# A change to a kernel

A Trainium2 kernel in raw Bass. Each change is traced through the code before it is run; then its result is given, and at the end why.

## The inputs

From the reference program:

~~~python
kernel_name = 'mk_gnn_resnorm_d2_gnn_r8_3cdf98'
~~~

The reference program's inputs, by name, type and shape:

~~~text
x: float32 [12500, 256]
src: int32 [200000]
dst: int32 [200000]
edge_type_64: int32 [200000]
L0_gnn_query_emb: float32 [256]
L0_gnn_Wq: float32 [256, 256]
L0_gnn_bq: float32 [256]
L0_gnn_Wk: float32 [256, 256]
L0_gnn_bk: float32 [256]
L0_gnn_Wv: float32 [256, 256]
L0_gnn_bv: float32 [256]
L0_gnn_rel_w: float32 [64, 64]
L0_gnn_Wo: float32 [256, 256]
L0_gnn_bo: float32 [256]
L0_gnn_gamma: float32 [256]
L0_gnn_beta: float32 [256]
L1_gnn_W1: float32 [256, 256]
L1_gnn_b1: float32 [256]
L1_gnn_W2: float32 [256, 256]
L1_gnn_b2: float32 [256]
L1_gnn_wa1: float32 [256]
L1_gnn_ba1: float32 [1]
L1_gnn_wa2: float32 [256]
L1_gnn_ba2: float32 [1]
~~~

## The kernel

This version passes the check below. Parts that the changes do not touch are left out, as marked.

~~~python
import concourse.bass as bass
from concourse import mybir
from contextlib import ExitStack
fp32 = mybir.dt.float32
bf16 = mybir.dt.bfloat16
i32 = mybir.dt.int32
u8 = mybir.dt.uint8
ALU = mybir.AluOpType
ACT = mybir.ActivationFunctionType
AX = mybir.AxisListType
P = 128
N = 12500
E = 200000
D = 256
H = 4
DH = D // H
R = 64
NB = -(-N // P)
LAST_ROWS = N - (NB - 1) * P
T = -(-E // P)
U = 4
# ... lines 22 to 26 left out
TG = -(-T // U)
# ... lines 28 to 36 left out
PAIRS = U // 2
IDS = U + PAIRS
X_RING = 6
DEEP = 10
G = -(-(T + NB - 1) // TURN) * V
QUARTER = G // 4
S = G * U
BANKS = -(-S // 512)
C = S // P
# ... lines 46 to 53 left out
PAD_NODE = NB * P - 1
EPS = 1e-5
LOWEST = -1.0e30
assert PIECE == U * DH and PIECE * PIECES == F and S % P == 0 and C * P >= T and PAD_NODE >= N and PAD_NODE < (1 << NODE_BITS) and NB <= P
# ... lines 58 to 69 left out
    def __init__(self, eng, sem, per_loop=0):
        self.eng, self.sem, self.per_loop, self.n, self.turn = eng, sem, per_loop, 0, 0
# ... lines 72 to 88 left out
def split_exactly(pool, step, numbers, parts, rest):
    step(pool.tensor_copy(parts[0], numbers))
    step(pool.tensor_tensor(rest, numbers, parts[0], ALU.subtract))
    step(pool.tensor_copy(parts[1], rest))
    step(pool.tensor_tensor(rest, rest, parts[1], ALU.subtract))
    step(pool.tensor_copy(parts[2], rest))
def early(b, n=2):
    return isinstance(b, int) and b < n
def skewed(eng, stages, step=None):
# ... lines 98 to 118 left out
    at = (g % QUARTER) * U
    return nc.values_load_multi_w_load_instructions(
        places[g // QUARTER * 32:g // QUARTER * 32 + 1, at:at + U], engines=[eng.engine], min_val=0, max_val=NB - 1,
        skip_runtime_bounds_check_because="the merged order of tiles and blocks ends at the last block")[1]
def slots_of(nc, eng, slots, g):
    at = (g % QUARTER) * U
    return nc.values_load_multi_w_load_instructions(
        slots[g // QUARTER * 32:g // QUARTER * 32 + 1, at:at + U], engines=[eng.engine], min_val=0, max_val=RING - 1,
        skip_runtime_bounds_check_because="the numbers were cut to the ring's size")[1]
def gnn_kernel(nc, x, src, dst, edge_type, query, wq, bq, wk, bk, wv, bv, rel_w, wo, bo, gamma, beta,
               w1, b1, w2, b2, wa1, ba1, wa2, ba2, out):
    with ExitStack() as ctx:
        def sb(name, shape, dt=fp32):
            return ctx.enter_context(nc.sbuf_tensor(name, shape, dt))
        def dram(name, shape, dt=fp32):
            return nc.dram_tensor(name, shape, dt, kind="Internal").ap()
        t = {"spent": []}
        t["kv_rows"] = dram("kv_rows", (N, 2 * D))
        t["vk_rows"] = dram("vk_rows", (N, 2 * D))
        t["v_edges"] = dram("v_edges", (G, P, U, D))
        t["xj_rows"] = dram("xj_rows", (N, XW))
        t["what_rows"] = dram("what_rows", (G, 2, IDS, P), bf16)
        t["local0_in"] = dram("local0_in", (P, S))
        t["a1_rows"] = dram("a1_rows", (S, P))
        t["sorted_keys"] = dram("sorted_keys", (1 << LOGN,), i32)
        t["node_tab"] = sb("node_tab", [P, NB * AW])
        t["ident"] = sb("ident", [P, P])
        t["ident_h"] = sb("ident_h", [P, P], bf16)
        t["iota"] = sb("iota", [P, P])
        t["ones"] = sb("ones", [P, P])
        t["ones_h"] = sb("ones_h", [P, P], bf16)
        t["a1_tab"] = sb("a1_tab", [P, NB])
        t["x"], t["src"], t["dst"], t["edge_type"], t["out"] = x, src, dst, edge_type, out
        with ExitStack() as layer0:
            t["other0"] = layer0.enter_context(nc.sbuf_tensor("other0", [P, S], i32))
            t["places0"] = layer0.enter_context(nc.sbuf_tensor("places0", [P, S // 4], i32))
            t["score"] = layer0.enter_context(nc.sbuf_tensor("score", [P, S * H], fp32))
            t["keys"] = [layer0.enter_context(nc.sbuf_tensor(f"keys{u}", [P, F], i32)) for u in range(2)]
            t["two_signs"] = layer0.enter_context(nc.sbuf_tensor("two_signs", [P, 8], fp32))
            t["local0"] = t["keys"][0][:, 0:S].bitcast(fp32)
            project(nc, t, query, wq, bq, wk, bk, wv, bv)
            build_steps(nc, t, 0)
            edge_scores(nc, t, rel_w)
            softmax_numerators(nc, t)
            aggregate(nc, t)
        t["other1"] = sb("other1", [P, S], i32)
        t["local1"] = sb("local1", [P, S])
        t["places1"] = sb("places1", [P, S // 4], i32)
        t["block_hot"] = sb("block_hot", [P, S])
        t["step_id"], t["tile_base"] = sb("step_id", [P, S // 4], i32), sb("tile_base", [P, C])
        t["tile_end1"] = sb("tile_end1", [P, C, 2])
        with ExitStack() as middle:
            t["score"] = middle.enter_context(nc.sbuf_tensor("scratch", [P, 16 * D], fp32))
            build_steps(nc, t, 1)
            update_nodes(nc, t, wo, bo, gamma, beta, w1, b1, w2, b2, wa1, ba1, wa2, ba2)
        attend(nc, t)
        finish(nc, t)
def project(nc, t, query, wq, bq, wk, bk, wv, bv):
    x, tab, ident, ones = t["x"], t["node_tab"], t["ident"], t["ones"]
    with ExitStack() as ctx:
        def sb(name, shape, dt=fp32):
            return ctx.enter_context(nc.sbuf_tensor(name, shape, dt))
        def pb(name, shape):
            return [ctx.enter_context(nc.psum_tensor(f"{name}{u}", shape, fp32)) for u in range(2)]
        def sem(name):
            t["spent"].append(ctx.enter_context(nc.semaphore(name)))
            return t["spent"][-1]
        x_in = [sb(f"x_in{u}", [P, D]) for u in range(4)]
        enh = [sb(f"enh{u}", [P, 2, P]) for u in range(2)]
        kv_out = [sb(f"kv_out{u}", [P, 2 * D]) for u in range(4)]
        w_qkv = sb("w_qkv", [P, 2, 3 * D])
        b_wide = sb("b_wide", [P, 3 * D])
        q_col, q01 = sb("q_col", [P, 2]), sb("q01", [P, 2])
        keys, two_signs = t["keys"], t["two_signs"]
        sign, pbit, pid = sb("sign", [P, 8]), sb("pbit", [P, 8], i32), sb("pid", [P, 1], i32)
        ps_xt, ps_q, ps_kv = pb("ps_xt", [P, 2, P]), pb("ps_node_q", [P, D]), pb("ps_node_kv", [P, 2 * D])
        consts_set, weights_in, biases_in = sem("consts_set"), sem("weights_in"), sem("biases_in")
        x_loaded, kv_stored = [sem(f"x_loaded{u}") for u in range(4)], [sem(f"kv_stored{u}") for u in range(4)]
        xt_ready, enh_ready, kv_done, q_done = sem("xt_ready"), sem("enh_ready"), sem("kv_done"), sem("q_done")
        kv_ready, q_kept, q01_ready, bias_ready = sem("kv_ready"), sem("q_kept"), sem("q01_ready"), sem("bias_ready")
        pool_step, keys_in, pads_set, key_step = sem("pool_step"), sem("keys_in"), sem("pads_set"), sem("key_step")
# ... lines 200 to 205 stand in the diff
            def load(b):
                r = rows_of(b)
                sp.dma_start(x_in[b % 4][0:r, :], x[b * P:b * P + r, :]).then_inc(x_loaded[b % 4], 16)
            load(0)
            with nc.allow_non_contiguous_dma(reason="256 numbers, once"):
                sp.dma_start(q_col[:, :], query.rearrange("(c p) -> p c", p=P)).then_inc(weights_in, 16)
            for n, w in ((1, wk), (2, wv), (0, wq)):
                sp.dma_start(w_qkv[:, :, n * D:(n + 1) * D], w.rearrange("(c p) n -> p c n", p=P)).then_inc(weights_in, 16)
            for b in range(1, 4):
                load(b)
            for n, a in enumerate((bq, bk, bv)):
                sp.dma_start(b_wide[:, n * D:(n + 1) * D], a.partition_broadcast(P)).then_inc(biases_in, 16)
            sp.wait_ge(pads_set, 1)
            for n, a in enumerate((t["src"], t["dst"])):
                sp.dma_start(keys[n][0:even_p, :], a[0:even_p * F].rearrange("(p f) -> p f", f=F)).then_inc(keys_in, 16)
                sp.dma_start(keys[n][even_p:full_p, :], a[even_p * F:full_p * F].rearrange("(p f) -> p f", f=F)).then_inc(keys_in, 16)
                sp.dma_start(keys[n][full_p:full_p + 1, 0:rest],
                             a[full_p * F:E].rearrange("(p f) -> p f", p=1)).then_inc(keys_in, 16)
            for b in range(NB):
# ... lines 225 to 230 stand in the diff
                for half in range(2):
                    sp.dma_start(t["vk_rows"][b * P:b * P + r, half * D:(half + 1) * D],
# ... lines 233 to 238 stand in the diff
            for m, base in ((t["ident"], 0.0), (t["ident_h"], 0.0)):
                step(nc.gpsimd.memset(m[:, :], base))
                step(nc.gpsimd.affine_select(out=m[:, :], in_=m[:, :], compare_op=ALU.not_equal, fill=1.0,
                                             base=0, pattern=[[-1, P]], channel_multiplier=1))
# ... lines 243 to 248 stand in the diff
                                allow_small_or_imprecise_dtypes=True))
            step(nc.gpsimd.iota(pid[:, :], [[1, 1]], base=0, channel_multiplier=1))
            step(nc.gpsimd.memset(t["a1_tab"][:, :], 0.0))
            step(nc.gpsimd.memset(t["ones_h"][:, :], 1.0))
            pool.sem_inc(consts_set, 1)
        @block.scalar
        def _(act):
            act.wait_ge(weights_in, 4 * 16)
            nc.scalar.mul(q01[:, :], q_col[:, :], 0.1).then_inc(q01_ready, 1)
            act.wait_ge(q01_ready, 1)
            for b in range(NB):
                act.wait_ge(xt_ready, b + 1)
                if b >= 2:
                    act.wait_ge(q_done, b - 1)
                for c in range(2):
                    last = nc.scalar.activation(enh[b % 2][:, c, :], ps_xt[b % 2][:, c, :], ACT.Identity, bias=q01[:, c:c + 1])
                last.then_inc(enh_ready, 1)
                if b == 0:
                    act.wait_ge(biases_in, 3 * 16)
                    nc.scalar.mul(b_wide[:, 0:D], b_wide[:, 0:D], float(DH) ** -0.5).then_inc(bias_ready, 1)
        @block.tensor
        def _(pe):
            def transpose(b):
                pe.wait_ge(x_loaded[b % 4], 16 * (b // 4 + 1))
                if b >= 2:
                    pe.wait_ge(enh_ready, b - 1)
                for c in range(2):
                    last = nc.tensor.transpose(ps_xt[b % 2][:, c, :], x_in[b % 4][:, c * P:(c + 1) * P], ident[:, :])
                last.then_inc(xt_ready, 1)
            pe.wait_ge(consts_set, 1)
            transpose(0)
            pe.wait_ge(weights_in, 4 * 16)
            for b in range(NB):
                if b + 1 < NB:
                    transpose(b + 1)
                pe.wait_ge(enh_ready, b + 1)
                if b >= 2:
                    pe.wait_ge(kv_ready, b - 1)
                for c in range(2):
                    last = nc.tensor.matmul(ps_kv[b % 2][:, :], enh[b % 2][:, c, :], w_qkv[:, c, D:3 * D], start=(c == 0), stop=(c == 1))
                last.then_inc(kv_done, 1)
                if b >= 2:
                    pe.wait_ge(q_kept, b - 1)
                for c in range(2):
                    last = nc.tensor.matmul(ps_q[b % 2][:, :], enh[b % 2][:, c, :], w_qkv[:, c, 0:D], start=(c == 0), stop=(c == 1))
                last.then_inc(q_done, 1)
        @block.vector
        def _(dve):
            pair = [keys[0][:, :].bitcast(fp32), keys[1][:, :].bitcast(fp32)]
            def sort():
                step = Serial(dve, key_step)
                dve.wait_ge(keys_in, 6 * 16)
                dve.wait_ge(consts_set, 2)
                dve.tensor_scalar(keys[0][:, :], keys[0][:, :], NODE_BITS, KEY_BIAS, ALU.logical_shift_left, ALU.bitwise_or).then_inc(key_step, 1)
                yield
                dve.wait_ge(key_step, 1)
                dve.tensor_tensor(keys[0][:, :], keys[0][:, :], keys[1][:, :], ALU.bitwise_or).then_inc(key_step, 1)
                yield
                step.n = 2
                for m in range(7):
                    step(dve.tensor_scalar(pbit[:, m:m + 1], pid[:, :], m, 1, ALU.logical_shift_right, ALU.bitwise_and))
                step(dve.tensor_scalar(sign[:, 0:7], pbit[:, 0:7], -2.0, 1.0, ALU.mult, ALU.add))
                step(dve.memset(sign[:, 7:8], 1.0))
                step(dve.tensor_tensor(two_signs[:, 0:7], sign[:, 0:7], sign[:, 1:8], ALU.mult))
                yield
                done, now = step.n, 0
                for k in range(1, FREE + 1):
                    z = pair[now]
                    if k == 1:
                        v = z.rearrange("p (n s w) -> p n s w", s=2, w=2)[:, :, 1, :]
                    elif k < FREE:
                        v = z.rearrange("p (n s w) -> p n s w", s=4, w=1 << (k - 1))[:, :, 1:3, :]
                    else:
                        v = z[:, F // 2:F]
                    dve.wait_ge(key_step, done)
                    dve.tensor_scalar(v, v, -1.0, None, ALU.mult).then_inc(key_step, 1)
                    done += 1
                    yield
                    if k == FREE:
                        dve.wait_ge(key_step, done)
                        dve.tensor_scalar(z, z, sign[:, 0:1], None, ALU.mult).then_inc(key_step, 1)
                        done += 1
                        yield
                    for j in range(k - 1, -1, -1):
                        a, b = (v.rearrange("p (n two d) -> p n two d", two=2, d=1 << j) for v in (pair[now], pair[1 - now]))
                        dve.wait_ge(key_step, done)
                        dve.tensor_tensor(b[:, :, 0, :], a[:, :, 0, :], a[:, :, 1, :], ALU.min)
                        yield
                        dve.tensor_tensor(b[:, :, 1, :], a[:, :, 0, :], a[:, :, 1, :], ALU.max).then_inc(key_step, 1)
                        done += 1
                        now = 1 - now
                        yield
                assert now == MERGES[0][1]
                dve.wait_ge(key_step, done)
            sorting = sort()
            dve.wait_ge(biases_in, 3 * 16)
            dve.wait_ge(bias_ready, 1)
            for b in range(NB):
                dve.wait_ge(kv_done, b + 1)
                if b >= 4:
                    dve.wait_ge(kv_stored[b % 4], 3 * 16 * (b // 4))
                dve.tensor_tensor(kv_out[b % 4][:, :], ps_kv[b % 2][:, :], b_wide[:, D:3 * D], ALU.add).then_inc(kv_ready, 1)
                if b >= 6:
                    next(sorting, None)
                dve.wait_ge(q_done, b + 1)
                dve.scalar_tensor_tensor(tab[:, b * AW:b * AW + D], ps_q[b % 2][:, :], float(DH) ** -0.5, b_wide[:, 0:D],
                                         ALU.mult, ALU.add).then_inc(q_kept, 1)
                if b >= 6 and b % 3:
                    next(sorting, None)
# ... lines 358 to 363 stand in the diff
            return ctx.enter_context(nc.sbuf_tensor(f"{name}_{layer}", shape, dt))
        def sem(name):
            t["spent"].append(ctx.enter_context(nc.semaphore(f"{name}_{layer}")))
            return t["spent"][-1]
# ... lines 368 to 374 stand in the diff
        partition = sb("partition", [P, 2])
        iota_p = sb("iota_p", [P, P])
        tile_end = t["tile_end1"] if layer else sb("tile_end", [P, C, 2])
        block_row = sb("block_row", [P, C, P])
        before = sb("before", [P, C, 2, P], bf16)
        hit = sb("hit", [P, C, 2, P])
        what = None if layer else sb("what", [P, 2, S], bf16)
        turned_what = None if layer else sb("turned_what", [P, 2, C, P], bf16)
        odd, odd_bits = sb("odd", [P, 1]), sb("odd_bits", [P, 1], i32)
        ps_tile = ctx.enter_context(nc.psum_tensor(f"ps_tile_{layer}", [P, BANKS * 4, P], fp32))
        ps_val = [ctx.enter_context(nc.psum_tensor(f"ps_val{k}_{layer}", [P, 4, P], fp32)) for k in range(BANKS)]
        pads_set, edges_in, pool_step, dve_step = sem("tile_pads"), sem("edges_in"), sem("steps_pool_step"), sem("steps_dve_step")
        ids_set, before_ready, tile_ready, far_ready = sem("ids_set"), sem("before_ready"), sem("tile_ready"), sem("far_ready")
        tile_left = sem("tile_left")
        hit_ready, val_ready = sem("hit_ready"), sem("val_ready")
        val_left = [sem(f"val_left{k}") for k in range(BANKS)]
        odd_set = sem("odd_set")
# ... lines 392 to 401 stand in the diff
            if layer:
                sp.dma_start(raw["key"][:, :, :], t["sorted_keys"][0:C * P * P].rearrange("(c q e) -> q c e", q=P, e=P))\
# ... lines 404 to 437 stand in the diff
            step(nc.gpsimd.iota(partition[:, :], [[P, 2]], base=0, channel_multiplier=1,
                                allow_small_or_imprecise_dtypes=True))
            step(nc.gpsimd.memset(tile_end[:, 0, 0:1], -1.0))
            pool.sem_inc(ids_set, 1)
            if layer:
                step(nc.gpsimd.iota(t["step_id"][:, :], [[1, S // 4]], base=0, channel_multiplier=S // 4 // 32))
                step(nc.gpsimd.iota(t["tile_base"][:, :], [[P, C]], base=1, channel_multiplier=0,
                                    allow_small_or_imprecise_dtypes=True))
# ... lines 446 to 452 stand in the diff
                if v > 0:
                    into = what[:, 1, :] if v == 2 else other
                    act.wait_ge(val_ready, n + 1)
                    nc.scalar.copy(into[:, chunks[0] * P:(chunks[-1] + 1) * P].rearrange("p (c s) -> p c s", s=P),
                                   ps_val[n % BANKS][:, 0:len(chunks), :]).then_inc(val_left[n % BANKS], 1)
            for k in range(BANKS):
                act.wait_ge(val_left[k], len(range(k, len(fills), BANKS)))
            if layer == 0:
                act.wait_ge(what_turned, 1)
                nc.scalar.activation(turned_what[:, 0, :, :], ps_what[:, 0, 0:C, :], ACT.Copy, bias=1.0).then_inc(what_copied, 1)
# ... lines 463 to 474 stand in the diff
            step(dve.tensor_scalar(tile_end[:, :, 1], last_block[:, :], partition[:, 0:1], None, ALU.add))
            step(dve.tensor_scalar(tile_end[:, 1:C, 0], tile_end[:, 0:C - 1, 1], -float(P), None, ALU.add))
            dve.tensor_tensor(before.rearrange("q c k s -> q (c k) s"), t["iota"][:, :].unsqueeze(1).broadcast_to([P, 2 * C, P]),
                              tile_end[:, :, :].rearrange("q c k -> q (c k)").unsqueeze(2).broadcast_to([P, 2 * C, P]), ALU.is_gt)\
                .then_inc(before_ready, 1)
            step(dve.tensor_copy(node[:, :, :].bitcast(fp32), node[:, :, :]))
            if layer:
                step(dve.tensor_scalar(raw["key"][:, :, :], raw["key"][:, :, :], NODE_MASK, None, ALU.bitwise_and))
                step(dve.tensor_copy(raw["key"][:, :, :].bitcast(fp32), raw["key"][:, :, :]))
            dve.wait_ge(tile_ready, 1)
            for k in range(2):
                step(dve.tensor_scalar(hit[:, :, k, :], ps_tile[:, 0:C, :], partition[:, k:k + 1], None, ALU.is_equal))
            dve.sem_inc(hit_ready, 1)
            step(dve.tensor_tensor(block_row[:, :, :], iota_p[:, :].unsqueeze(1).broadcast_to([P, C, P]), ps_tile[:, 0:C, :],
                                   ALU.subtract))
            dve.sem_inc(tile_left, 1)
            row = block_row[:, :, :].rearrange("p c s -> p (c s)")
            if layer:
                step(dve.tensor_scalar(t["block_hot"][:, :], row, partition[:, 0:1], None, ALU.is_equal))
            for quarter in range(4):
                step(dve.tensor_copy(places[32 * quarter:32 * quarter + 1, :],
                                     row[32 * quarter:32 * quarter + 1, quarter * S // 4:(quarter + 1) * S // 4]))
            for n, (v, chunks) in enumerate(fills):
                if v == 0:
                    dve.wait_ge(val_ready, n + 1)
                    dve.scalar_tensor_tensor(local[:, chunks[0] * P:(chunks[-1] + 1) * P].rearrange("p (c s) -> p c s", s=P),
                                             block_row[:, chunks[0]:chunks[-1] + 1, :], -float(P),
                                             ps_val[n % BANKS][:, 0:len(chunks), :], ALU.mult, ALU.add).then_inc(val_left[n % BANKS], 1)
            for k in range(BANKS):
                dve.wait_ge(val_left[k], len(range(k, len(fills), BANKS)))
            if layer == 0:
                step(dve.tensor_scalar(what[:, 0, :], local[:, :], -1.0, float(P), ALU.max, ALU.min))
                dve.sem_inc(nodes_set, 1)
                step(dve.tensor_copy(odd_bits[:, :], partition[:, 0:1]))
                step(dve.tensor_scalar(odd_bits[:, :], odd_bits[:, :], 1, None, ALU.bitwise_and))
                dve.tensor_scalar(odd[:, :], odd_bits[:, :], float(R), 1.0, ALU.mult, ALU.add).then_inc(odd_set, 1)
        @block.tensor
        def _(pe):
            pe.wait_ge(before_ready, 1)
            for j in range(BANKS):
                chunks = range(j * 4, min(C, j * 4 + 4))
                for k in range(2):
                    last = nc.tensor.matmul(ps_tile[:, chunks[0]:chunks[-1] + 1, :], t["ones_h"][:, :],
                                            before[:, chunks[0]:chunks[-1] + 1, k, :], start=(k == 0), stop=(k == 1))
            last.then_inc(tile_ready, 1)
            pe.wait_ge(hit_ready, 1)
            if layer == 0:
                pe.wait_ge(far_ready, 2)
            for n, (v, chunks) in enumerate(fills):
                if n >= BANKS:
                    pe.wait_ge(val_left[n % BANKS], n // BANKS)
                for c in chunks:
                    if layer and v:
                        last = nc.tensor.transpose(ps_val[n % BANKS][:, c - chunks[0], :], arrays[v][:, c, :].bitcast(fp32), t["ident"][:, :])
                        continue
                    near = [c - 1, c] if c else [c]
                    for a in near:
                        last = nc.tensor.matmul(ps_val[n % BANKS][:, c - chunks[0], :], arrays[v][:, a, :].bitcast(fp32),
                                                hit[:, c, a - c + 1, :], start=(a == near[0]), stop=(a == c))
                last.then_inc(val_ready, 1)
            if layer == 0:
                pe.wait_ge(tile_left, 1)
                pe.wait_ge(nodes_set, 1)
                for n in range(2):
                    for c in range(C):
                        last = nc.tensor.transpose(ps_what[:, n, c, :], what[:, n, c * P:(c + 1) * P], t["ident_h"][:, :])
                    last.then_inc(what_turned, 1)
def edge_scores(nc, t, rel_w):
    with ExitStack() as ctx:
        def sb(name, shape, dt=fp32):
            return ctx.enter_context(nc.sbuf_tensor(name, shape, dt))
        def pb(name, shape, dt=fp32):
            return ctx.enter_context(nc.psum_tensor(name, shape, dt))
        def sem(name):
            t["spent"].append(ctx.enter_context(nc.semaphore(name)))
            return t["spent"][-1]
        rel_02 = sb("rel_02", [2 * R, 2, DH])
        rows = [sb(f"s_rows{u}", [P, U, 2 * D]) for u in range(KV_RING)]
        minus_p = sb("minus_p", [P, 1])
        id_rows = [sb(f"id_rows{u}", [2, IDS * P], bf16) for u in range(ID_RING)]
# ... lines 555 to 562 left out
        ps_rel = [half[:, 0, :].rearrange("p (k d) -> p k d", d=DH) for half in ps_small]
        ps_flip = [half[:, 1, :] for half in ps_small]
# ... lines 565 to 577 left out
        def _(sp):
            sp.wait_ge(rel_zeroed, 1)
            for half in range(2):
                sp.dma_start(rel_in[half * R:(half + 1) * R, half, :], rel_w).then_inc(weights_in, 16)
# ... lines 582 to 615 left out
        def _(act):
            def load_ids(g):
                act.dma_start(id_rows[g % ID_RING][:, :], t["what_rows"][g, :, :, :].rearrange("h n e -> h (n e)"))\
# ... lines 619 to 624 left out
            for g in range(G + REL_LAG):
# ... lines 626 to 638 left out
                if r >= 0:
                    for f, (at, _) in enumerate(MERGES):
# ... lines 641 to 649 left out
        def _(dve):
            def halves(now, distance, first, end):
                return (z[:, first:end].rearrange("p (n two d) -> p n two d", two=2, d=distance) for z in (pair[now], pair[1 - now]))
            def merge():
# ... lines 654 to 701 left out
                dve.sem_inc(merged, 1)
                yield
            merging = merge()
            for g in range(G):
                key = rows[g % KV_RING][:, :, :].rearrange("p (pair two) (half d) -> p pair (two half) d", two=2, half=2)[:, :, 0:4:3, :]
# ... lines 707 to 716 left out
                dve.tensor_reduce(t["score"][:, g * U * H:(g + 1) * U * H].rearrange("p (pair two h) -> p pair two h", two=2, h=H), by_head, AX.X, ALU.add)\
# ... lines 718 to 722 left out
        def _(pe):
# ... lines 724 to 731 left out
            for g in range(G):
# ... lines 733 to 740 left out
                for f, (at, _) in enumerate(MERGES):
# ... lines 742 to 744 left out
                for j in range(PAIRS):
# ... lines 746 to 753 left out
                for f, (at, source) in enumerate(MERGES):
# ... lines 755 to 761 left out
def softmax_numerators(nc, t):
    with ExitStack() as ctx:
        def sb(name, shape, dt=fp32):
            return ctx.enter_context(nc.sbuf_tensor(name, shape, dt))
        def sem(name):
            t["spent"].append(ctx.enter_context(nc.semaphore(name)))
            return t["spent"][-1]
        W = S * H
        tab = t["node_tab"]
        y, fwd, bwd = tab[:, 0:W], tab[:, W:2 * W], tab[:, 2 * W:3 * W]
        loc, valid, pen = (tab[:, 3 * W + k * S:3 * W + (k + 1) * S] for k in range(3))
        score = t["score"]
# ... lines 774 to 780 left out
        differs = by_edge(fwd[:, 0:S])
        ends = sb("ends", [P, 4, C, H])
        rows = [score[0:H, k * S:(k + 1) * S] for k in range(2)] + [sb(f"node_row{k}", [H, S])[:, :] for k in range(2)]
        cont, cont_pen = sb("cont", [H, S + 1]), rows[2]
        reach = [sb("reach", [H, S])[:, :], rows[3]]
# ... lines 786 to 798 left out
        def _(pe):
# ... lines 800 to 803 left out
            for c in range(C):
                if c >= 2:
                    pe.wait_ge(y_copied, c - 1)
                s = score[:, c * P * H:(c + 1) * P * H].rearrange("p (s h) -> p h s", h=H)
# ... lines 808 to 848 left out
        def _(act):
            act.wait_ge(loc_turned, 1)
            nc.scalar.copy(loc, ps_rows[:, 0:S]).then_inc(loc_copied, 1)
# ... lines 852 to 854 left out
            for k in range(2):
                act.wait_ge(nodes_turned, k + 1)
                nc.scalar.copy(rows[2 + k], ps_rows[0:H, 0:S]).then_inc(nodes_copied, 1)
            act.wait_ge(reach_ready, 1)
            nc.scalar.activation(cont_pen, cont[:, 0:S], ACT.Copy, scale=-LOWEST, bias=LOWEST).then_inc(pens_ready, 1)
# ... lines 860 to 862 left out
            for k in range(2):
                act.wait_ge(ends_turned, k + 1)
                nc.scalar.copy(rows[k], ps_rows[0:H, 0:S]).then_inc(ends_copied, 1)
            for c in range(C):
                act.wait_ge(w_turned, c + 1)
                nc.scalar.activation(score[:, c * P * H:(c + 1) * P * H].rearrange("p (s h) -> p h s", h=H), ps_y[c % 2][:, :, :],
# ... lines 869 to 871 left out
        def _(dve):
# ... lines 873 to 891 left out
            dve.sem_inc(nodes_ready, 1)
# ... lines 893 to 895 left out
            dve.memset(cont[:, S:S + 1], 0.0)
# ... lines 897 to 900 left out
            step(dve.tensor_tensor(cont[:, 1:S], first_node[:, 1:S], last_node[:, 0:S - 1], ALU.is_equal))
            step(dve.tensor_tensor(first_node[:, :], first_node[:, :], last_node[:, :], ALU.is_equal))
            dve.sem_inc(reach_ready, 1)
            step(dve.tensor_tensor(reach[0], first_node, cont[:, 0:S], ALU.mult))
            dve.sem_inc(reach_ready, 1)
            dve.tensor_tensor(reach[1], first_node, cont[:, 1:S + 1], ALU.mult).then_inc(reach_ready, 1)
            step(dve.tensor_tensor_scan(bwd[:, ::-1], restart[:, W:0:-1], y[:, ::-1], LOWEST, ALU.add, ALU.max))
            step(dve.tensor_copy(ends[:, 1, :, :], by_head(bwd)[:, :, :, 0]))
            dve.sem_inc(ends_ready, 1)
            dve.wait_ge(pens_ready, 3)
            dve.memset(carry[0][:, 0:1], LOWEST)
            step(dve.memset(carry[1][:, S - 1:S], LOWEST))
            dve.wait_ge(ends_copied, 1)
            step(dve.tensor_tensor_scan(leave_end[:, :], reach[0], leave_end[:, :], LOWEST, ALU.add, ALU.max))
            step(dve.tensor_tensor(carry[0][:, 1:S], leave_end[:, 0:S - 1], cont_pen[:, 1:S], ALU.add))
            dve.wait_ge(ends_copied, 2)
            step(dve.tensor_tensor_scan(leave_start[:, ::-1], reach[1][:, ::-1], leave_start[:, ::-1], LOWEST, ALU.add, ALU.max))
            step(dve.tensor_tensor(carry[1][:, 0:S - 1], leave_start[:, 1:S], cont_pen[:, 1:S], ALU.add))
            dve.sem_inc(carry_ready, 1)
# ... lines 920 to 939 left out
def aggregate(nc, t):
    with ExitStack() as ctx:
        def sb(name, shape, dt=fp32):
            return ctx.enter_context(nc.sbuf_tensor(name, shape, dt))
        def sem(name):
            return ctx.enter_context(nc.semaphore(name))
# ... lines 946 to 965 left out
        def _(pool):
            for spent in t["spent"]:
                pool.sem_clear(spent)
            for g in range(G):
                pool.wait_ge(rows_in[g % DEEP], 16 * (g // DEEP + 1))
                weight = t["score"][:, g * U * H:(g + 1) * U * H].rearrange("p (k h) -> p k h", h=H)
# ... lines 972 to 974 left out
        def _(act):
# ... lines 976 to 982 left out
            def put_weights(g):
                if g >= DEEP:
                    act.wait_ge(summed, g - DEEP + 1)
                nc.scalar.copy(terms[g % DEEP][:, :, D:AW],
                               t["score"][:, g * U * H:(g + 1) * U * H].rearrange("p (k h) -> p k h", h=H)).then_inc(weights_put, 1)
# ... lines 988 to 999 left out
        def _(dve):
# ... lines 1001 to 1015 left out
            for g in range(G):
                for k, acc in enumerate(sums):
# ... lines 1018 to 1042 left out
def update_nodes(nc, t, wo, bo, gamma, beta, w1, b1, w2, b2, wa1, ba1, wa2, ba2):
    with ExitStack() as ctx:
        def sb(name, shape, dt=fp32):
            return ctx.enter_context(nc.sbuf_tensor(name, shape, dt))
        def ring(name, shape, n=4):
            return [sb(f"{name}{u}", shape) for u in range(n)]
        def pb(name, shape):
            return [ctx.enter_context(nc.psum_tensor(f"{name}{u}", shape, fp32)) for u in range(2)]
        def sem(name):
            return ctx.enter_context(nc.semaphore(name))
# ... lines 1053 to 1062 left out
        msg, y, z, x1 = ([t["score"][:, (4 * k + u) * D:(4 * k + u + 1) * D] for u in range(4)] for k in range(4))
# ... lines 1064 to 1068 left out
        weights_in, pads_set, b_parts_in, pool_step = sem("n_weights_in"), sem("xj_pads_set"), nc.alloc_semaphore(name="n_b_parts_in"), sem("pool_step6")
# ... lines 1070 to 1082 left out
        def _(sp):
            for k, b in enumerate((bo, b1, b2)):
# ... lines 1085 to 1101 left out
            for k, (w, a) in enumerate(((w1, ba1), (w2, ba2))):
# ... lines 1103 to 1116 left out
        def _(pool):
            step = Serial(pool, pool_step)
            for u in range(4):
                nc.gpsimd.memset(hx[u][:, 2 * D:D + XW], 0.0).then_inc(pads_set, 1)
            nc.gpsimd.memset(eps[:, :], EPS).then_inc(pads_set, 1)
# ... lines 1122 to 1136 left out
        def _(act):
            act.wait_ge(pads_set, 5)
# ... lines 1139 to 1219 left out
        def _(dve):
# ... lines 1221 to 1226 left out
            dve.wait_ge(pads_set, 5)
# ... lines 1228 to 1291 left out
def attend(nc, t):
    with ExitStack() as ctx:
        def sb(name, shape, dt=fp32):
            return ctx.enter_context(nc.sbuf_tensor(name, shape, dt))
        def sem(name):
            return ctx.enter_context(nc.semaphore(name))
        tab = t["node_tab"]
        rows = sb("t_rows", [P, RING * XW])
        slots, needs = sb("t_slots", [P, S // 4], i32), sb("t_needs", [P, S // 16], i32)
        ends_at, ends_diag, ends = sb("t_ends_at", [P, C]), sb("t_ends_diag", [P, C, P // U]), sb("t_ends", [1, C * P // U], i32)
# ... lines 1302 to 1309 left out
        a1_turned, a1_staged, a1_spread, a1_copied, a1_stored = (sem(f"t_a1_{n}") for n in ("turned", "staged", "spread", "copied", "stored"))
# ... lines 1311 to 1315 left out
        def _(sp):
            for n, (lo, hi) in enumerate(halves):
# ... lines 1318 to 1321 left out
            for j in range(TG):
                sp.wait_ge(rows_in[j % LANDING], 16 * U * (j // LANDING + 1))
                sp.sem_inc(landed, 1)
                if 0 <= j - 4 < TG - LANDING:
                    end = sp.value_load(ends[0:1, j - 4:j - 3], min_val=U, max_val=S)
                    sp.wait_ge(summed, end)
                    sp.sem_inc(freed, 1)
# ... lines 1329 to 1339 left out
        def _(act):
            act.wait_ge(a1_turned, 1)
            nc.scalar.copy(a1_stage[:, :], ps_a1).then_inc(a1_staged, 1)
            for n, (lo, hi) in enumerate(halves):
# ... lines 1344 to 1408 left out
        def _(pe):
            nc.tensor.transpose(ps_a1, t["a1_tab"][:, :], t["ident"][:, :]).then_inc(a1_turned, 1)
            pe.wait_ge(a1_staged, 1)
            for n, (lo, hi) in enumerate(halves):
# ... lines 1413 to 1430 left out
def finish(nc, t):
    with ExitStack() as ctx:
        def sem(name):
            return ctx.enter_context(nc.semaphore(name))
# ... lines 1435 to 1438 left out
        stored = [sem(f"f_stored{u}") for u in range(8)]
# ... lines 1440 to 1444 left out
        def _(sp):
            for b in range(0, NB, 2):
                sp.wait_ge(normed, b + 1)
                r = rows_of(b)
                sp.dma_start(t["out"][b * P:b * P + r, :], y[b % 8][0:r, :]).then_inc(stored[b % 8], 16)
            for u in range(0, 8, 2):
                sp.wait_ge(stored[u], 16 * len(range(u, NB, 8)))
        @block.scalar
        def _(act):
# ... lines 1454 to 1457 left out
            def store(b):
                if b % 2:
                    act.wait_ge(normed, b + 1)
                    r = rows_of(b)
                    act.dma_start(t["out"][b * P:b * P + r, :], y[b % 8][0:r, :]).then_inc(stored[b % 8], 16)
# ... lines 1463 to 1466 left out
            for u in range(1, 8, 2):
                act.wait_ge(stored[u], 16 * len(range(u, NB, 8)))
        @block.vector
        def _(dve):
# ... lines 1471 to 1476 left out
            def normalise(b):
                dve.wait_ge(over_ready, b + 1)
                if b >= 8:
                    dve.wait_ge(stored[b % 8], 16 * (b // 8))
# ... lines 1481 to 1490 left out
_INS = ["x", "src", "dst", "edge_type_64", "L0_gnn_query_emb", "L0_gnn_Wq", "L0_gnn_bq", "L0_gnn_Wk", "L0_gnn_bk",
# ... lines 1492 to 1507 left out
~~~

## The check

Each version is built for the chip and then run in the instruction-level simulator with its race detector on. The run must end, and the outputs must be finite and agree with the reference within bounds. A version can fail by a data race, a semaphore race, a deadlock, NaN or inf, wrong values, a read of memory that it has not written, or a refusal by the build. The simulator fills memory that was never written with NaN and refuses most reads of bytes that still belong to an earlier tile. The race detector takes semaphore waits and drains, with what follows from them, as order. Queue order serves between TensorE's matmuls and transposes, except in the row-tile case below; on another engine it does not order a compute instruction's write after an earlier compute instruction's read, whatever the distance. It also counts as data races, when nothing orders them, two engines on one PSUM bank and 32-partition quadrant, reads included; two matmuls from different row tiles of one tiling mode into one bank and quadrant; and two Pool instructions in which different Q7 cores both read or both write the same 16 partitions, the cores being counted from each operand's start partition. A wait on an engine's compute instruction covers its earlier compute instructions. Most reads of SBUF or PSUM bytes last written under another tensor's name are refused, padding included.

## Change 1, to the kernel above

~~~diff
--- before.py
+++ after.py
@@ -200,6 +200,10 @@
         full_p = E // F
         even_p = full_p // 32 * 32
         rest = E - full_p * F
+        lists, lists_in, lists_padded = raw_lists(t, ("dst", "src", "edge_type")), sem("lists_in"), sem("lists_padded")
+        full_c = T // P
+        full_q = E // P - full_c * P
+        last_e = E - (full_c * P + full_q) * P
         block = ctx.enter_context(nc.Block())
         @block.sync
         def _(sp):
@@ -225,6 +229,15 @@
                 if b + 4 < NB:
                     sp.wait_ge(xt_ready, b + 1)
                     load(b + 4)
+                if b == 8:
+                    sp.wait_ge(lists_padded, 3)
+                    for n, into in lists.items():
+                        a = t[n]
+                        sp.dma_start(into[:, 0:full_c, :], a[0:full_c * P * P].rearrange("(c q e) -> q c e", q=P, e=P)).then_inc(lists_in, 16)
+                        sp.dma_start(into[0:full_q, full_c, :],
+                                     a[full_c * P * P:(full_c * P + full_q) * P].rearrange("(q e) -> q e", e=P)).then_inc(lists_in, 16)
+                        sp.dma_start(into[full_q:full_q + 1, full_c, 0:last_e],
+                                     a[E - last_e:E].rearrange("(q e) -> q e", q=1)).then_inc(lists_in, 16)
                 r = rows_of(b)
                 sp.wait_ge(kv_ready, b + 1)
                 sp.dma_start(t["kv_rows"][b * P:b * P + r, :], kv_out[b % 4][0:r, :]).then_inc(kv_stored[b % 4], 16)
@@ -233,6 +246,7 @@
                                  kv_out[b % 4][0:r, (1 - half) * D:(2 - half) * D]).then_inc(kv_stored[b % 4], 16)
             for u in range(4):
                 sp.wait_ge(kv_stored[u], 3 * 16 * len(range(u, NB, 4)))
+            sp.wait_ge(lists_in, 3 * 3 * 16)
         @block.gpsimd
         def _(pool):
             step = Serial(pool, pool_step)
@@ -243,6 +257,8 @@
             pool.sem_inc(consts_set, 1)
             step(nc.gpsimd.memset(keys[0][96:P, :], PAD_NODE))
             nc.gpsimd.memset(keys[1][96:P, :], 0).then_inc(pads_set, 1)
+            for into, pad in zip(lists.values(), (PAD_NODE, 0, 0)):
+                nc.gpsimd.memset(into[:, full_c:C, :], pad).then_inc(lists_padded, 1)
             pool.wait_ge(pads_set, 1)
             step(nc.gpsimd.memset(ones[:, :], 1.0))
             step(nc.gpsimd.iota(t["iota"][:, :], [[1, P]], base=0, channel_multiplier=0,
@@ -358,6 +374,8 @@
             for _ in sorting:
                 pass
             dve.wait_ge(q_kept, NB)
+def raw_lists(t, names):
+    return {n: t["score"][:, k * S:(k + 1) * S].bitcast(i32).rearrange("q (c e) -> q c e", e=P) for k, n in enumerate(names)}
 def build_steps(nc, t, layer):
     with ExitStack() as ctx:
         def sb(name, shape, dt=fp32):
@@ -368,7 +386,7 @@
         names = (("dst", "src", "edge_type"), ("key",))[layer]
         other, places = t[f"other{layer}"], t[f"places{layer}"]
         local = t["local1"] if layer else sb("local_made", [P, S])
-        raw = {n: t["score"][:, k * S:(k + 1) * S].bitcast(i32).rearrange("q (c e) -> q c e", e=P) for k, n in enumerate(names)}
+        raw = raw_lists(t, names)
         node = sb("sorted_src", [P, C, P], i32) if layer else raw["dst"]
         arrays = [node, raw["key"]] if layer else [node, raw["src"], raw["edge_type"]]
         last_block = sb("last_block", [P, C], i32)
@@ -392,10 +410,6 @@
         nodes_set, what_turned, what_copied, stored = sem("nodes_set"), sem("what_turned"), sem("what_copied"), sem("steps_stored")
         ps_what = ps_tile[:, :, :].rearrange("p c s -> p (c s)").bitcast(bf16).rearrange("p (n c e) -> p n c e", n=2, e=P)
         fills = [(v, range(j * 4, min(C, j * 4 + 4))) for j in range(BANKS) for v in range(len(arrays))]
-        full_c = T // P
-        full_q = E // P - full_c * P
-        rest = E - (full_c * P + full_q) * P
-        loads = 1 if layer else 3 * 3
         block = ctx.enter_context(nc.Block())
         @block.sync
         def _(sp):
@@ -404,34 +418,20 @@
                     .then_inc(edges_in, 16)
                 sp.wait_ge(edges_in, 16)
                 return
-            sp.wait_ge(pads_set, 1)
-            for n in names:
-                a = t[n]
-                sp.dma_start(raw[n][:, 0:full_c, :], a[0:full_c * P * P].rearrange("(c q e) -> q c e", q=P, e=P)).then_inc(edges_in, 16)
-                sp.dma_start(raw[n][0:full_q, full_c, :],
-                             a[full_c * P * P:(full_c * P + full_q) * P].rearrange("(q e) -> q e", e=P)).then_inc(edges_in, 16)
-                sp.dma_start(raw[n][full_q:full_q + 1, full_c, 0:rest],
-                             a[E - rest:E].rearrange("(q e) -> q e", q=1)).then_inc(edges_in, 16)
             sp.wait_ge(nodes_set, 1)
             sp.dma_start(t["local0_in"], local[:, :]).then_inc(stored, 16)
             by_chunk = t["what_rows"].rearrange("(c g) h k e -> g c h k e", g=P // U)
             sp.wait_ge(what_copied, 1)
-            for half in range(2):
-                for k in range(U):
-                    sp.dma_start(by_chunk[:, :, half, k, :], turned_what[k::U, 0, :, :]).then_inc(stored, 16)
+            for k in range(U):
+                sp.dma_start(by_chunk[:, :, 0, k, :], turned_what[k::U, 0, :, :]).then_inc(stored, 16)
             sp.wait_ge(what_copied, 2)
-            for half in range(2):
-                for j in range(PAIRS):
-                    sp.dma_start(by_chunk[:, :, half, U + j, :], turned_what[2 * j + half::U, 1, :, :]).then_inc(stored, 16)
+            for j in range(PAIRS):
+                sp.dma_start(by_chunk[:, :, 0, U + j, :], turned_what[2 * j::U, 1, :, :]).then_inc(stored, 16)
             sp.wait_ge(stored, (1 + 2 * IDS) * 16)
         @block.gpsimd
         def _(pool):
             step = Serial(pool, pool_step)
-            if layer == 0:
-                for n, pad in zip(names, (PAD_NODE, 0, 0)):
-                    step(nc.gpsimd.memset(raw[n][:, full_c:C, :], pad))
-                pool.sem_inc(pads_set, 1)
-            else:
+            if layer:
                 step(nc.gpsimd.memset(places[:, :], 0))
             step(nc.gpsimd.iota(iota_p[:, :], [[1, P]], base=P, channel_multiplier=0,
                                 allow_small_or_imprecise_dtypes=True))
@@ -446,7 +446,6 @@
         @block.scalar
         def _(act):
             if layer == 0:
-                act.wait_ge(edges_in, loads * 16)
                 for a in arrays[1:]:
                     nc.scalar.copy(a[:, :, :].bitcast(fp32), a[:, :, :]).then_inc(far_ready, 1)
             for n, (v, chunks) in enumerate(fills):
@@ -463,12 +462,18 @@
                 act.wait_ge(what_turned, 2)
                 act.wait_ge(odd_set, 1)
                 nc.scalar.activation(turned_what[:, 1, :, :], ps_what[:, 1, 0:C, :], ACT.Identity, bias=odd[:, 0:1]).then_inc(what_copied, 1)
+                by_chunk = t["what_rows"].rearrange("(c g) h k e -> g c h k e", g=P // U)
+                act.wait_ge(what_copied, 2)
+                for k in range(U):
+                    act.dma_start(by_chunk[:, :, 1, k, :], turned_what[k::U, 0, :, :]).then_inc(stored, 16)
+                for j in range(PAIRS):
+                    act.dma_start(by_chunk[:, :, 1, U + j, :], turned_what[2 * j + 1::U, 1, :, :]).then_inc(stored, 16)
         @block.vector
         def _(dve):
             step = Serial(dve, dve_step)
             dve.wait_ge(ids_set, 1)
-            dve.wait_ge(edges_in, loads * 16)
             if layer:
+                dve.wait_ge(edges_in, 16)
                 step(dve.tensor_scalar(node[:, :, :], raw["key"][:, :, :], NODE_BITS, NODE_MASK,
                                        ALU.logical_shift_right, ALU.bitwise_and))
             step(dve.tensor_scalar(last_block[:, :], node[:, :, P - 1], 7, None, ALU.logical_shift_right))
~~~

### Trace

1. The hunks, in order.
- Hunk 1: `project` gains `lists` (views of `t["score"]`), semaphores `lists_in` and `lists_padded`, and `full_c`, `full_q`, `last_e`.
- Hunk 2: SP at `b == 8` waits `lists_padded >= 3` and issues nine loads on `lists_in`.
- Hunk 3: SP ends `project` with `lists_in >= 144`.
- Hunk 4: Pool gains three pad memsets on `lists_padded`, after the `keys[1]` memset.
- Hunks 5 and 6: `raw_lists` is factored out with the same expression.
- Hunk 7: `full_c`, `full_q`, `rest` and `loads` leave `build_steps`.
- Hunk 8: SP loses the layer-0 loads and the half-1 stores of `what_rows`. Pool loses the pads and `pads_set`.
- Hunk 9: ACT loses its `edges_in` wait.
- Hunk 10: ACT gains the half-1 stores on `stored`. The DVE `edges_in` wait is kept for layer 1 only.

2. Shapes. T = ceil(200000/128) = 1563, so `full_c` = 12. E // P = 1562, so `full_q` = 1562 − 1536 = 26, and `last_e` = 200000 − 1562·128 = 64. The assert `C * P >= T` gives C ≥ 13, so `full_c:C` is not empty. The loads cover chunks 0 to 11, then rows 0 to 25 of chunk 12, then row 26 columns 0 to 63. Their destinations are disjoint and the expressions match the removed ones. `last_e` does not collide with `rest`, which the key loads still use. The three views take 3·S of the S·H = 4·S words of `score`.

3. Removed names. `loads` was used in the ACT and DVE waits, and both uses are gone or rewritten. `full_c`, `full_q` and `rest` appear in no printed line that remains in `build_steps`. `lists` is in scope for both the SP and Pool closures.

4. Does anything else in `project` touch `score`? The printed writers are the pads and the nine loads. The sort works on `keys`, and `local0` aliases `keys[0]`, not `score`. The views carry the same tensor name as the later reader, `raw_lists(t, names)`.

5. Pads against loads. Chunk 12 is written by both. Each memset has `.then_inc(lists_padded, 1)`, and SP holds `sp.wait_ge(lists_padded, 3)`. That is the full count of the only three increments, so all pads are complete before the first load. Pool reaches the memsets with no wait on another engine, so no cycle forms.

6. `lists_in`. Nine DMAs × 16 = 144 = `3 * 3 * 16`. It has a single wait, at the full total, and NB = 98 so `b == 8` occurs once. No partial count is ever waited on.

7. Order into `build_steps` with the `edges_in` waits removed. ACT reads `raw["src"]` at once, and DVE reads `raw["dst"]` after `ids_set`. The order now comes from SP's closing wait plus the boundary between the two `nc.Block()` contexts. The DVE line `t["iota"][:, :].unsqueeze(1)` in `build_steps` reads Pool's write from `project` with no printed cross-block semaphore. `ones_h` and `ident_h` are read the same way, so the boundary carries order. With `sp.wait_ge(lists_in, 3 * 3 * 16)` ahead of it, the loaded bytes fall under that order. The Trainium skill does not say what the boundary emits.

8. Pool neighbours of the new memsets. The sequence is now:
- `step(memset(keys[0][96:P]))`
- `memset(keys[1][96:P, :], 0).then_inc(pads_set, 1)`
- three memsets of `into[:, full_c:C, :]`
- `pool.wait_ge(pads_set, 1)`

Before the change, the wait followed the `keys[1]` memset directly. It therefore separated that memset from `memset(ones[:, :])`, which spans 128 partitions from partition 0. Now three full-partition memsets stand between the memset and the wait.

9. Do different cores write the same 16 partitions? The check counts cores from each operand's start partition. `keys[1][96:P]` starts at 96, so core 0 writes partitions 96 to 111 and core 1 writes 112 to 127. `into[:, 12:C, :]` starts at 0, so core 6 writes 96 to 111 and core 7 writes 112 to 127. Both instructions write, and the cores differ on the same partition groups. The rule as stated speaks of partitions, not of bytes or tensors, so `keys[1]` versus `score` does not remove the conflict.

10. Is the pair ordered? No wait, `step` or drain stands between the `keys[1]` memset and the first pad memset. That memset is not wrapped in `step`, and neither are the pads. The body of `Serial` is left out. It cannot matter here, since neither instruction passes through it, and a wait from the earlier `step` can cover only `keys[0]` and what precedes it. The Trainium skill, "GPSIMD Engine Reference", states that consecutive Pool instructions are not a barrier between Q7 cores. The check does not take queue order on Pool either. The only wait on `pads_set` comes after all three pads, so the pair is unordered on every schedule. This is a data race early in `project`.

11. The pads among themselves and after. All three start at partition 0, so each core keeps its own partitions, and the columns k·S + 1536 onward are disjoint. `memset(ones)` and the iotas also start at 0 and write other tensors. These pairs are clean.

12. Pool in `build_steps`, layer 0. The removed block took the `pads_set` increment and SP's wait on it together. `iota_p` is now first on the queue, and `ids_set` still follows the stepped instructions.

13. ACT stores. `act.wait_ge(what_copied, 2)` is met by ACT's two own activations, the total for layer 0, and so covers `turned_what[:, 0]` and `[:, 1]`. SP's waits at 1 and 2 count increments from one in-order engine. SP writes half 0 and ACT half 1 of `what_rows`, which are disjoint. The sources `k::U` and `2*j + 1::U` match the old `half = 1` case. ACT is a legal issuer of plain bf16-to-bf16 DMAs.

14. `stored`. SP issues 1 + 4 + 2 = 7 DMAs and ACT 4 + 2 = 6, so 13 in all. IDS = 6 gives (1 + 12)·16 = 208 = 13·16. The one wait is at the full count, across both queues. The ACT stores sit inside `if layer == 0`, and layer 1 returns early on SP.

15. Layer 1. `dve.wait_ge(edges_in, 16)` equals the old `loads * 16` with `loads = 1`, so nothing changes there. The semaphore count in `project` grows by two, and no SBUF is added.

16. Weighing. Counts, shapes and the moved stores close at their lines. The cross-block order in step 7 is supported by existing cross-block reads and would be met later in any case. The fault met first is the unordered Pool pair of steps 9 and 10, writing partitions 96 to 127 from different cores. The forecast is a data race reported near the start of `project`.

Verdict before the run: it fails with a data race (chance of passing: 14 in 100).

### Result

The version failed with a data race.

~~~text
RaceCondition: Serialization hazard (Pool instruction with Q7 core 0 writing SBUF partitions 96-111 then Pool instruction with Q7 core 6 writing SBUF partitions 96-111): the earlier instruction is Pool instruction #11 and engine Pool is only synchronized with Pool instructions through #10 when the current instruction issues; two Q7 cores both reading, or both writing, the same 16 SBUF partitions at the same time can corrupt data and hang the Pool engine (seen on trn2 hardware). Make the Pool engine wait for the earlier instruction's completion before it issues the current one.
Earlier instruction:
I-682 :  PL Memset wait:S[pool_step]>=5 out=[dt.int32@keys1_set+196608:[[2048, 32], [1, 2048]]] mode=Const constant=0  update:S[pads_set]++1
Current instruction:
I-683 :  PL Memset out=[dt.int32@score_set+1536:[[6656, 128], [1, 128]]] mode=Const constant=12543  update:S[lists_padded]++1
~~~

## Trying a fix

Steps 8 to 10 found it: I-682 is the `keys[1][96:P, :]` memset, core 0 on partitions 96-111; I-683 is the first pad memset, core 6 there. Pool is synchronized only through #10, not #11. The existing `pads_set` wait must precede the pads.

~~~diff
--- before.py
+++ after.py
@@ -258,7 +258,7 @@
             step(nc.gpsimd.memset(keys[0][96:P, :], PAD_NODE))
             nc.gpsimd.memset(keys[1][96:P, :], 0).then_inc(pads_set, 1)
+            pool.wait_ge(pads_set, 1)
             for into, pad in zip(lists.values(), (PAD_NODE, 0, 0)):
                 nc.gpsimd.memset(into[:, full_c:C, :], pad).then_inc(lists_padded, 1)
-            pool.wait_ge(pads_set, 1)
             step(nc.gpsimd.memset(ones[:, :], 1.0))
             step(nc.gpsimd.iota(t["iota"][:, :], [[1, P]], base=0, channel_multiplier=0,
~~~

The wait now completes the memset that starts at partition 96 before any operand starting at 0 is issued. The pads and the following `ones` memset share one core split and write disjoint bytes, so they need no wait between them. No count changes, and no cycle forms, since Pool itself raises `pads_set`. What remains is a fault the early stop hid, in the block boundary or the moved stores, whose counts close at 208. Chance of passing: 88 in 100.

The patched version passed the check.

The run confirms the reordering, and that the pads pass with no wait among themselves; the patched version was not run on a chip. The patch cures the fault. It gives up only the overlap of the `keys[1]` memset with the pads. "The existing `pads_set` wait must precede the pads" is too strong: any Pool wait on that memset would do. "Before any operand starting at 0" means the later ones, since `memset(m[:, :], base)` comes earlier.

## Why change 1 failed

The rule that decides the case comes from the check and the message: two Pool instructions in which different Q7 cores both read or both write the same 16 partitions must be ordered, whichever tensors they touch. Here both write. Before the change, `pool.wait_ge(pads_set, 1)` came directly behind the `keys[1]` memset and held back `memset(ones[:, :], 1.0)`.

The message says this overlap can corrupt data and hang Pool on trn2. This kernel was not run on a chip.

The trace in hindsight. The forecast was right, and steps 8 to 10 decided it. One sentence of step 10 is too wide: "The only wait on `pads_set` comes after all three pads". SP also holds `sp.wait_ge(pads_set, 1)` before the key loads. The Pool wait is the only one printed on Pool, and SP's does not order Pool's pair, so the conclusion stands.

Step 10 set aside the left-out `Serial`; the message agrees, with the `pool_step` wait on the earlier memset and no wait on the pad. Step 7 rested on an inference about the block boundary, and the reads it cites do not support it. In `project`, `dve.wait_ge(consts_set, 2)` already orders DVE behind the write of `t["iota"]`, and `pe.wait_ge(consts_set, 1)` orders PE behind `ident_h`. The write of `ones_h` lies before the same second increment, so it reaches PE through DVE's wait and `before_ready`. None of the three needs the boundary. The patched version keeps the layer-0 `edges_in` waits removed and passes, so the check accepts that order. It also leaves the pads without waits among themselves, so the run bears out step 11 there.

To carry over. When inserting Pool instructions, check whether they land between an earlier Pool instruction and the wait that followed it. If the two operands start at different partitions and different cores would both read or both write the same 16-partition group, Pool has to wait for the earlier instruction, or drain, before it issues the later one, even for different tensors.
